# A change to a kernel

A Trainium2 kernel in raw Bass. Each change is traced through the code before it is run; then its result is given, and at the end why.

## The inputs

From the reference program:

~~~python
kernel_name = 'mk_conv_seq_d4_conv_nhwc256_ffa9a0'
~~~

The reference program's inputs, by name, type and shape:

~~~text
x: float32 [2, 64, 64, 256]
L0_conv_Wq: float32 [256, 256]
L0_conv_Wk: float32 [256, 256]
L0_conv_Wv1: float32 [256, 256]
L0_conv_Wv2: float32 [256, 256]
L0_conv_Wo: float32 [256, 256]
L0_conv_ln_agg_g: float32 [256]
L0_conv_ln_agg_b: float32 [256]
L0_conv_W1: float32 [256, 512]
L0_conv_b1: float32 [512]
L0_conv_W2: float32 [512, 256]
L0_conv_b2: float32 [256]
L0_conv_ln_out_g: float32 [256]
L0_conv_ln_out_b: float32 [256]
L1_conv_ln_gamma: float32 [256]
L1_conv_ln_beta: float32 [256]
L1_conv_w_q: float32 [256, 256]
L1_conv_b_q: float32 [256]
L1_conv_w_k: float32 [256, 256]
L1_conv_b_k: float32 [256]
L1_conv_w_v: float32 [256, 256]
L1_conv_b_v: float32 [256]
L1_conv_w_p: float32 [256, 256]
L1_conv_b_p: float32 [256]
L2_conv_Wq: float32 [256, 256]
L2_conv_Wk: float32 [256, 256]
L2_conv_Wv1: float32 [256, 256]
L2_conv_Wv2: float32 [256, 256]
L2_conv_Wo: float32 [256, 256]
L2_conv_ln_agg_g: float32 [256]
L2_conv_ln_agg_b: float32 [256]
L2_conv_W1: float32 [256, 512]
L2_conv_b1: float32 [512]
L2_conv_W2: float32 [512, 256]
L2_conv_b2: float32 [256]
L2_conv_ln_out_g: float32 [256]
L2_conv_ln_out_b: float32 [256]
L3_conv_kernel: float32 [3, 3, 256]
~~~

## The kernel

This version passes the check below. Parts that the changes do not touch are left out, as marked.

~~~python
from contextlib import ExitStack
import numpy as np
import concourse.bass as bass
from concourse import mybir
F32 = mybir.dt.float32
F32R = mybir.dt.float32r
ALU = mybir.AluOpType
ACT = mybir.ActivationFunctionType
AX_X = mybir.AxisListType.X
AX_XY = mybir.AxisListType.XY
P = 128
B, N, E, H = 2, 64, 256, 8
D = E // H
KC = E // P
F = 2 * E
FC = F // P
R = P // D
BANK = 512
PAIRS = N // 2
GROUPS = N // 4
HD = 5
HPOOL = H - HD
CU = 16
REGIONS = E // 64
EPS_TRI = 1e-5
EPS_GLOBAL = 1e-3
TOK = N * N
KT = TOK // P
CHUNK = TOK // BANK
class Step:
    def __init__(self, half, odd, per=2):
        self.half, self.odd, self.per = half, odd, per
    def __add__(self, k):
        return Step(self.half, self.odd + k, self.per)
    def __sub__(self, k):
        return self + -k
    @property
    def slot(self):
        return self.odd % 2
    @property
    def pair(self):
        return self.half + self.odd // 2
    @property
    def number(self):
        return self.half * self.per + self.odd
CREDIT = 96
def after(step, per=1, nth=None):
    return step.number * per + (per if nth is None else nth) + CREDIT
def slot_after(step, dmas=1):
    return (step.pair + 1) * (16 * dmas) + CREDIT
def quarter(sems, n):
    return list(sems)[n::4]
def credit_share(eng, sems, n):
    for sem in quarter(sems, n):
        eng.sem_inc(sem, CREDIT)
# ... lines 56 to 88 left out
def inverse_root(eng, lib, variance, root, to, tmp, sem, step):
    lib.reciprocal(to, root).then_inc(sem, 1)
    eng.wait_ge(sem, after(step, 5, 1))
    lib.tensor_tensor(tmp, to, to, ALU.mult).then_inc(sem, 1)
# ... lines 93 to 97 left out
    lib.tensor_tensor(to, to, tmp, ALU.mult).then_inc(sem, 1)
    eng.wait_ge(sem, after(step, 5))
def high_part(lib, to, of):
    return lib.tensor_copy(to, of)
def triangle_layer(nc, consts, x, w, out, name):
    with ExitStack() as ctx:
        def sb(what, shape):
            return ctx.enter_context(nc.sbuf_tensor(f"{name}_{what}", shape, F32))
        def sem(what):
            return ctx.enter_context(nc.semaphore(f"{name}_{what}"))
        psum = ctx.enter_context(nc.psum_tensor(f"{name}_psum", [P, 8, BANK], F32))
        eye = consts["eye"][:, :]
        wv1, wo = sb("wv1", [P, KC, E]), sb("wo", [P, REGIONS, E])
        w1, w2 = sb("w1", [P, KC, F]), sb("w2", [P, FC, E])
        agg_g, agg_b, b1 = sb("agg_g", [P, KC]), sb("agg_b", [P, KC]), sb("b1", [P, FC])
        out_g, out_b, b2 = sb("out_g", [P, E]), sb("out_b", [P, E]), sb("b2", [P, KC])
        row_mask = sb("row_mask", [P, 2])
        v2 = sb("v2", [P, E, N])
        scores = sb("scores", [P, R * N, N])
# ... lines 117 to 145 stand in the diff
        stats1, stats2 = small[:, 48:54], small[:, 54:60]
        root, near, rstd, shift = (small[:, 60 + 2 * k:62 + 2 * k] for k in range(4))
        eps = small[:, 70:71]
        x_toks = x.rearrange("b (s i) j c -> b s (i j) c", i=2)
        x_cols = x.rearrange("b r (s j) c -> b s j r c", j=2)
# ... lines 151 to 158 stand in the diff
                 "probs_ready", "a_mm", "a_copy", "d_ready", "p_ready", "unit_mm",
                 "o_copy", "wo_mm", "h0_ready", "stats1", "mean1", "stats2",
                 "mean2", "root", "rstd", "hn_ready", "hT_mm", "hT_copy", "w1_mm",
                 "relu_ready", "w2_mm", "on_ready", "scaled", "out_ready", "out_stored",
                 "settled", "sp_settled")
        s = {k: sem(k) for k in names}
        with nc.Block() as block:
            @block.gpsimd
            def _(pool):
                credit_share(pool, s.values(), 0)
            @block.scalar
            def _(act):
                credit_share(act, s.values(), 1)
            @block.sync
            def _(sp):
                credit_share(sp, s.values(), 2)
            @block.vector
            def _(dve):
                credit_share(dve, s.values(), 3)
                for i in range(2):
                    ins = nc.vector.tensor_reduce(row_mask[:, i:i + 1],
                                                  eye.rearrange("p (g i q) -> p i g q", g=4, i=2)[:, i], AX_XY, ALU.add)
                ins.then_inc(mask_made, 1)
# ... lines 182 to 197 stand in the diff
                s_psum = psum[:, 4:8, 0:E]
                @block.sync
                def _(sp):
                    def load(g, i):
                        sp.wait_ge(s["xT_mm"], after(g - 2))
                        for t in range(2):
                            sp.dma_start(x_row[g.slot][:, t, :],
                                         x_toks[bass.ds(b, 1), bass.ds(i * 2 + t, 1)].rearrange("a s p c -> p (a s c)")
                                         ).then_inc(rows_in[g.slot], 16)
                            for j in range(2):
                                sp.dma_start(x_col[g.slot][N * j:N * j + N, t, :],
                                             x_cols[bass.ds(b, 1), bass.ds(i * 2 + t, 1), j].rearrange("a s r c -> r (a s c)")
                                             ).then_inc(cols_in[g.slot], 16)
                    def load_weights(sp):
                        for dst, src in ((wv1, w["Wv1"]), (w1, w["W1"]), (w2, w["W2"])):
                            sp.dma_start(dst[:, :, :], src.rearrange("(k p) n -> p k n", p=P)).then_inc(weights_in, 16)
                        wo_rows = w["Wo"].rearrange("(k q g) n -> g q k n", k=REGIONS, g=4)
                        for g in range(4):
                            for i in range(2):
                                rows = slice(32 * g + 16 * i, 32 * g + 16 * i + 16)
                                sp.dma_start(wo[rows, :, :], wo_rows[g]).then_inc(weights_in, 16)
                        for dst, src in ((agg_g, w["ln_agg_g"]), (agg_b, w["ln_agg_b"]), (b1, w["b1"]), (b2, w["b2"])):
                            sp.dma_start(dst[:, :], src.rearrange("(k p) -> p k", p=P), allow_slow_non_contiguous=True).then_inc(weights_in, 16)
                        for dst, src in ((out_g, w["ln_out_g"]), (out_b, w["ln_out_b"])):
                            sp.dma_start(dst[:, :], src.rearrange("(a n) -> a n", a=1).to_broadcast([P, E])).then_inc(weights_in, 16)
# ... lines 223 to 229 stand in the diff
                        for u in range(2):
                            load(Step(half + i, 2 + u), i * 2 + 2 + u)
                    sp.wait_ge(weights_in, (b + 1) * (16 * WEIGHTS))
# ... lines 233 to 350 stand in the diff
            ND, NPL = len(ORDINAL["D"]), len(ORDINAL["P"])
            LOW = P
            LAST_LOW = ORDINAL["D"][LOW // CU - 1]
            A, OW, T, V, Y, X, Z = (0, 1), 2, 3, 4, 5, 6, 7
            HALF = PAIRS // 2
            moments = psum[:, X, E:E + 4]
            mean_of, var_of = (moments.rearrange("p (a b) -> p b a", b=2)[:, k] for k in range(2))
            tmp1, tmp2 = (psum[:, X, E + 4 + 2 * k:E + 6 + 2 * k] for k in range(2))
            h0 = psum[:, Y, 0:E]
            def first_channel(u):
                e = UNITS[u]
                return (0 if e == "D" else HD * D) + ORDINAL[e].index(u) * CU
# ... lines 363 to 374 left out
            def single_steps(eng, body):
                first = b * PAIRS
                def straight(n):
                    body(Step(first, n, 1), n + 1 < PAIRS, 0 <= n < PAIRS, 0 <= n - 1 < PAIRS,
# ... lines 379 to 381 left out
                with eng.Fori(2, PAIRS - 2) as n:
                    body(Step(first + n, 0, 1), True, True, True, True, n)
                for n in range(PAIRS - 2, PAIRS + 2):
                    straight(n)
            def after_root(n, nth=5, per=5):
                return (n.number + b - 1) * per + nth + CREDIT
# ... lines 388 to 394 left out
            with nc.Block() as block:
                @block.sync
                def _(sp):
                    def load_pair(m, i):
                        sp.wait_ge(s["pairT_mm"], after(m - 1))
                        sp.dma_start(x_pair, x_toks[bass.ds(b, 1), bass.ds(i, 1)].rearrange("a s p c -> p (a s c)")
                                     ).then_inc(s["pair_in"], 16)
                    def load_res(m, i):
                        sp.wait_ge(s["h0_ready"], after(m - 1))
                        sp.dma_start(x_res, x_toks[bass.ds(b, 1), bass.ds(i, 1)].rearrange("a s p c -> p (a s c)")
                                     ).then_inc(s["res_in"], 16)
                    def store(m, i):
                        sp.wait_ge(s["out_ready"], after(m))
                        sp.dma_start(out_toks[bass.ds(b, 1), bass.ds(i, 1)].rearrange("a s p c -> p (a s c)"),
                                     on).then_inc(s["out_stored"], 16)
# ... lines 410 to 427 left out
                def _(pe):
                    def unit(n, u):
                        if UNITS[u] == "D":
                            k = ORDINAL["D"].index(u)
                            pe.wait_ge(s["d_ready"], after(n, ND, k + 1))
                            src = prod_d[k % 2]
                        else:
                            k = ORDINAL["P"].index(u)
                            pe.wait_ge(s["p_ready"], after(n, NPL, k + 1))
                            src = prod_p[k % 2]
# ... lines 438 to 442 left out
                        for at_ in range(CU):
                            c = first_channel(u) + at_
                            region, g = c // N, c % 4
                            mm = nc.tensor.matmul(psum[32 * g:32 * g + 32, OW, region * N:region * N + N],
                                                  v1_diag[:, c * 32:c * 32 + 32], src[:, at_ * N:at_ * N + N],
                                                  start=(u == 0 and at_ < 4), stop=(u == NU - 1 and at_ >= CU - 4),
                                                  skip_group_check=True)
                        mm.then_inc(s["unit_mm"], 1)
                    def body(n, prep, units, dense, last, i):
                        nxt, prv, old = n + 1, n - 1, n - 2
# ... lines 453 to 455 left out
                        if dense:
                            pe.wait_ge(s["o_copy"], after(prv))
                            pe.wait_ge(s["hT_copy"], after(prv - 1))
                            for k in range(REGIONS):
# ... lines 460 to 501 left out
                        if dense:
                            pe.wait_ge(s["hn_ready"], after(prv))
# ... lines 504 to 509 left out
                        if dense:
                            pe.wait_ge(s["hT_copy"], after(prv))
                            pe.wait_ge(s["relu_ready"], after(prv - 1))
# ... lines 513 to 524 left out
                def _(act):
                    def body(n, prep, units, dense, last, i):
                        nxt, prv, old = n + 1, n - 1, n - 2
                        if last:
                            act.wait_ge(s["w1_mm"], after(old))
                            act.wait_ge(s["w2_mm"], after(old - 1))
                            for f in range(FC):
                                ins = nc.scalar.activation(reluT[:, f * P:f * P + P], psum[:, Z, f * P:f * P + P],
                                                           ACT.Relu, bias=b1[:, f:f + 1])
                            ins.then_inc(s["relu_ready"], 1)
                        if prep:
                            act.wait_ge(s["a_copy"], after(nxt - 1))
                            for c in range(2 * R):
                                r, ii = divmod(c, 2)
                                ins = nc.scalar.activation(
# ... lines 540 to 543 left out
                            ins.then_inc(s["exp_ready"], 1)
                        if dense or last:
                            if dense:
                                act.wait_ge(s["mean1"], after(prv))
# ... lines 548 to 550 left out
                        if prep:
                            act.wait_ge(s["pairT_mm"], after(nxt))
                            act.wait_ge(s["v1_mm"], after(nxt - 1))
                            nc.scalar.activation(x_pairT, psum[:, V, 0:E], ACT.Copy).then_inc(s["pairT_copy"], 1)
                        if dense:
                            act.wait_ge(s["rstd"], after_root(n, 5))
                            act.wait_ge(s["hT_mm"], after(prv - 1))
# ... lines 558 to 571 left out
                        if dense:
                            act.wait_ge(s["hT_mm"], after(prv))
                            act.wait_ge(s["w2_mm"], after(prv - 1))
                            for k in range(KC):
                                ins = nc.scalar.activation(hT[:, k * P:k * P + P], psum[:, Y, k * P:k * P + P], ACT.Identity,
                                                           bias=agg_b[:, k:k + 1], scale=agg_g[:, k:k + 1])
                            ins.then_inc(s["hT_copy"], 1)
                        if prep:
                            act.wait_ge(s["v1_mm"], after(nxt))
                            act.wait_ge(s["v1_diag_zero"], b + 1 + CREDIT)
                            act.wait_ge(s["unit_mm"], after(nxt - 1, NU, LAST_LOW + 1))
                            put_v1(0).then_inc(s["v1_low"], 1)
                        if units:
                            act.wait_ge(s["unit_mm"], after(n, NU))
                            act.wait_ge(s["wo_mm"], after(n - 1))
                            for ii in range(2):
                                ins = nc.scalar.activation(o_sb[:, :, ii, :],
                                                           psum[:, OW, 0:E].rearrange("p (k j) -> p k j", k=REGIONS),
                                                           ACT.Copy, scale=row_mask[:, ii:ii + 1])
                            ins.then_inc(s["o_copy"], 1)
# ... lines 592 to 594 left out
                    def put_v1(upper):
                        for ii in range(2):
                            rows = slice(N * ii, N * ii + N)
                            first = v1_diag[rows, LOW * 32 * upper + 16 * ii:]
                            to = bass.AP(first.tensor, first.offset,
                                         [list(first.ap[0]), [64 * 32, 2], [4 * 32 + 1, 16], [32, 4]])
                            ins = nc.scalar.activation(to, psum[rows, V, E + LOW * upper:E + LOW * upper + LOW].rearrange(
# ... lines 602 to 605 left out
                def _(dve):
# ... lines 607 to 614 left out
                    def body(n, prep, units, dense, last, i):
                        nxt, prv, old = n + 1, n - 1, n - 2
                        if isinstance(i, int) and i == -1:
                            nc.vector.memset(psum[:, X, E:E + 8], 1.0).then_inc(s["small_set"], 1)
                            nc.vector.memset(eps, EPS_TRI).then_inc(s["small_set"], 1)
                            dve.wait_ge(s["small_set"], b * 2 + 2 + CREDIT)
# ... lines 621 to 623 left out
                        if dense:
                            dve.wait_ge(s["wo_mm"], after(prv))
                            dve.wait_ge(s["res_in"], slot_after_each(prv))
                            dve.wait_ge(s["hT_mm"], after(prv - 1))
                            nc.vector.tensor_tensor(h0, h0, x_res, ALU.add).then_inc(s["h0_ready"], 1)
# ... lines 629 to 640 left out
                        if dense:
                            dve.wait_ge(s["h0_ready"], after(prv))
# ... lines 643 to 646 left out
                        if dense:
                            dve.wait_ge(s["stats1"], after(prv))
# ... lines 649 to 657 left out
                        if dense or last:
# ... lines 659 to 665 left out
                            dve.wait_ge(s["hn_ready"], after(prv - 1))
# ... lines 667 to 674 left out
                    nc.vector.tensor_tensor(b1[:, :], b1[:, :], psum[:, Z, 0:FC], ALU.subtract).then_inc(b1_made, 1)
# ... lines 676 to 680 left out
                def _(pool):
# ... lines 682 to 690 left out
                    def body(n, prep, units, dense, last, i):
                        old = n - 2
                        if isinstance(i, int) and i == -1:
                            nc.gpsimd.memset(v1_diag, 0.0).then_inc(s["v1_diag_zero"], 1)
                        if units:
                            for u in range(0, 6):
                                unit(n, u)
                        if last:
                            pool.wait_ge(s["on_ready"], after(old))
                            nc.gpsimd.tensor_tensor(on, on, out_g[:, :], ALU.mult).then_inc(s["scaled"], 1)
                            pool.wait_ge(s["scaled"], after(old))
                            nc.gpsimd.tensor_tensor(on, on, out_b[:, :], ALU.add
                                                    ).then_inc(s["out_ready"], 1)
                    pair_steps(pool, body)
        clear(nc, [weights_in, mask_made, b1_mm, b1_made, b_made, *s.values()])
def global_layer(nc, consts, x, w, xn_dram, q_dram, out):
# ... lines 707 to 710 left out
    with ExitStack() as ctx:
        def sb(what, shape, dtype=F32):
            return ctx.enter_context(nc.sbuf_tensor(f"global_{what}", shape, dtype))
        def sem(what):
            return ctx.enter_context(nc.semaphore(f"global_{what}"))
        psum = ctx.enter_context(nc.psum_tensor("global_psum", [P, 8, BANK], F32))
        eye = consts["eye"][:, :]
        wq, wk, wv, wp = (sb(k, [P, KC, E]) for k in ("wq", "wk", "wv", "wp"))
# ... lines 719 to 726 left out
        work = sb("work", [P, 10816])
        at = [0]
        def part(n):
            at[0] += n
            return work[:, at[0] - n:at[0]]
# ... lines 732 to 739 left out
        at[0] = 0
        rows = [part(TOK) for _ in range(2)]
        qT = [part(KC * P).rearrange("p (k n) -> p k n", k=KC) for _ in range(2)]
# ... lines 743 to 764 left out
        with nc.Block() as block:
            @block.sync
            def _(sp):
                n = 0
                for dst, src in ((wq, w["w_q"]), (wk, w["w_k"]), (wv, w["w_v"]), (wp, w["w_p"])):
                    sp.dma_start(dst[:, :, :], src.rearrange("(k p) n -> p k n", p=P)).then_inc(weights_in, 16)
                    n += 1
                for dst, src in ((bq, w["b_q"]), (bk, w["b_k"]), (bv, w["b_v"])):
                    sp.dma_start(dst[:, :], src.rearrange("(k p) -> p k", p=P), allow_slow_non_contiguous=True).then_inc(weights_in, 16)
                    n += 1
                for dst, src in ((gamma, w["ln_gamma"]), (beta, w["ln_beta"]), (bp, w["b_p"])):
                    sp.dma_start(dst[:, :], src.rearrange("(a n) -> a n", a=1).to_broadcast([P, E])).then_inc(weights_in, 16)
# ... lines 777 to 805 left out
            def _(dve):
# ... lines 807 to 811 left out
                nc.vector.tensor_copy(wv[:, :, :], psum[:, 1, :].rearrange("p (k n) -> p k n", k=KC)).then_inc(fold_copy, 1)
# ... lines 813 to 817 left out
        with nc.Fori(0, B) as b:
# ... lines 819 to 827 left out
            with nc.Block() as block:
                @block.sync
                def _(sp):
# ... lines 831 to 834 left out
                    def store(g, i):
# ... lines 836 to 838 left out
                        sp.wait_ge(s["q_copy"], after(g, KC))
# ... lines 840 to 857 left out
                def _(dve):
                    def norm(g):
                        dve.wait_ge(x_loaded[g.slot], slot_after(g))
                        dve.wait_ge(s["centred"], after(g - 1, T4))
                        for t in range(T4):
                            ins = nc.vector.bn_stats(stats[:, 6 * t:6 * t + 6], x_in[g.slot][:, t, :])
                        ins.then_inc(s["stats"], 1)
                        dve.wait_ge(s["stats"], after(g))
                        settle(dve, s["settled"])
                        for t in range(T4):
                            ins = nc.vector.bn_aggr(mv[:, 2 * t:2 * t + 2], stats[:, 6 * t:6 * t + 6])
                        ins.then_inc(s["mean"], 1)
# ... lines 870 to 875 left out
                        for t in range(T4):
                            nc.vector.tensor_scalar(centred[:, t, :], x_in[g.slot][:, t, :], mv[:, 2 * t:2 * t + 1],
                                                    rstd[:, t:t + 1], ALU.subtract, ALU.mult).then_inc(s["centred"], 1)
                    def body(g, i, norms, ahead, now):
                        if norms:
                            norm(g + 2)
                        if now:
                            keys, tiles = bass.ds(i * BANK, BANK), bass.ds(i * T4, T4)
                            dve.wait_ge(s["k_sum"], after(g, KC))
                            high_part(nc.vector, k_high[:, :, keys], k_sum).then_inc(s["k_high"], 1)
                            dve.wait_ge(s["v_mm"], after(g))
                            v_psum = psum[:, 6:8, :].rearrange("p a (t c) -> p (a t) c", c=E)
                            high_part(nc.vector, v_high[:, tiles, :], v_psum).then_inc(s["v_high"], 1)
                            dve.wait_ge(s["v_high"], after(g))
                            nc.vector.tensor_tensor(v_low[:, tiles, :], v_psum, v_high[:, tiles, :].bitcast(F32), ALU.subtract
                                                    ).then_inc(s["v_low"], 1)
# ... lines 892 to 894 left out
                    def body(g, i, low):
                        pool.wait_ge(s["centred"], after(g, T4))
                        pool.wait_ge(xn_stored[(g - 2).slot], slot_after(g - 2))
                        pool.wait_ge(s["xT_mm"], after(g - 2))
                        nc.gpsimd.tensor_tensor(xn[g.slot], centred, gamma[:, :].unsqueeze(1).to_broadcast([P, T4, E]),
                                                ALU.mult).then_inc(s["scaled"], 1)
                        pool.wait_ge(s["scaled"], after(g))
                        nc.gpsimd.tensor_tensor(xn[g.slot], xn[g.slot], beta[:, :].unsqueeze(1).to_broadcast([P, T4, E]),
                                                ALU.add).then_inc(s["xn_ready"], 1)
                        if low:
                            split(g - 2, i - 2)
# ... lines 906 to 919 left out
                def _(pe):
                    def project(to, wt, g):
                        for m in range(KC):
                            for k in range(KC):
                                mm = nc.tensor.matmul(psum[:, to + m, :], wt[:, k, m * P:m * P + P], xnT[g.slot][:, k, :],
                                                      start=(k == 0), stop=(k == KC - 1))
                        return mm
# ... lines 927 to 951 left out
                    def body(g, i, norms, ahead, now):
                        if now:
                            act.wait_ge(s["q_mm"], after(g))
                            act.wait_ge(q_stored[(g - 2).slot], slot_after(g - 2, KC))
                            for k in range(KC):
                                nc.scalar.activation(qT_out[g.slot][:, k, :], psum[:, 2 + k, :], ACT.Identity,
                                                     bias=bq[:, k:k + 1]).then_inc(s["q_copy"], 1)
                        if norms:
                            act.wait_ge(s["variance"], after(g + 2))
                            nc.scalar.activation(root, variance, ACT.Sqrt).then_inc(s["root"], 1)
                        if now:
                            act.wait_ge(s["k_mm"], after(g))
                            act.wait_ge(s["k_low"], after(g - 1))
                            for k in range(KC):
                                nc.scalar.activation(k_sum[:, k, :], psum[:, 4 + k, :], ACT.Identity,
                                                     bias=bk[:, k:k + 1]).then_inc(s["k_sum"], 1)
                        if ahead:
                            act.wait_ge(s["xT_mm"], after(g + 1))
                            act.wait_ge(s["v_mm"], after(g - 1))
                            for k in range(KC):
                                nc.scalar.activation(xnT[(g + 1).slot][:, k, :], psum[:, k, :], ACT.Copy).then_inc(s["xT_copy"], 1)
# ... lines 973 to 987 left out
            with nc.Block() as block:
# ... lines 989 to 1022 left out
                def _(pe):
                    def body(n, scores, probs, dense, i):
                        nxt, prv = n + 1, n - 1
# ... lines 1026 to 1066 left out
                def _(act):
                    def body(n, scores, probs, dense, i):
                        nxt, prv = n + 1, n - 1
                        for c in range(CHUNK):
                            if scores:
                                act.wait_ge(s["scores_mm"], after(nxt, CHUNK, c + 1))
                                if c == 0:
                                    act.wait_ge(s["pT_mm"], after(nxt - 2, CHUNK))
                                nc.scalar.activation(rows[nxt.slot][:, c * BANK:(c + 1) * BANK], psum[:, SB[c % 2], :],
                                                     ACT.Copy).then_inc(s["scores_copy"], 1)
                        if scores:
                            act.wait_ge(s["neg_max"], after(nxt))
                            for e in range(EXPS):
                                part_ = rows[nxt.slot][:, e * (TOK // EXPS):(e + 1) * (TOK // EXPS)]
                                nc.scalar.activation(part_, part_, ACT.Exp, bias=neg_max[nxt.slot], scale=scale,
                                                     accum_out=sums[nxt.slot][:, e:e + 1]).then_inc(s["exp_ready"], 1)
                    tile_steps(act, body)
                @block.vector
                def _(dve):
# ... lines 1086 to 1092 left out
                    def body(n, scores, probs, dense, i):
                        nxt, prv = n + 1, n - 1
# ... lines 1095 to 1108 left out
                        for at_, op in enumerate(ORDER):
                            what, c = op[0], int(op[1:])
# ... lines 1111 to 1148 left out
def conv_layer(nc, consts, x, taps, out):
    G = N // 8
    NP = N + 2
    with ExitStack() as ctx:
        def sb(what, shape):
            return ctx.enter_context(nc.sbuf_tensor(f"conv_{what}", shape, F32))
        def sem(what):
            return ctx.enter_context(nc.semaphore(f"conv_{what}"))
        psum = ctx.enter_context(nc.psum_tensor("conv_psum", [P, 8, BANK], F32))
# ... lines 1158 to 1188 left out
        with nc.Fori(0, B) as b:
# ... lines 1190 to 1198 left out
            with nc.Block() as block:
# ... lines 1200 to 1221 left out
                def _(pe):
                    def body(g, i, ahead, now):
# ... lines 1224 to 1232 left out
                        if now:
# ... lines 1234 to 1236 left out
                            for t in range(4):
                                for k in range(KC):
                                    to = psum[:, 4 + 2 * g.slot + t // 2, (t % 2) * E + k * P:(t % 2) * E + k * P + P]
# ... lines 1240 to 1248 left out
                    def body(g, i, ahead, now):
                        if now:
                            act.wait_ge(s["image_copy"], rows_in(g, i))
                            act.wait_ge(s["back_mm"], after(g - 2))
                            for q, (dy, dx) in enumerate(PROD):
                                for k in range(KC):
                                    nc.scalar.activation(prod[g.slot][:, q, k, :].rearrange("p (r c) -> p r c", c=N),
                                                         img[:, k, bass.ds(i * 8 + dy, 8), dx:dx + N], ACT.Copy,
                                                         scale=tap[:, k, dy * 3 + dx:dy * 3 + dx + 1]).then_inc(s["products"], 1)
                        if ahead:
                            nxt = g + 2
                            act.wait_ge(s["xT_mm"], after(nxt))
                            for k in range(KC):
                                nc.scalar.activation(img[:, k, bass.ds((i + 2) * 8 + 1, 8), 1:N + 1],
                                                     psum[:, 2 * nxt.slot + k, :].rearrange("p (r c) -> p r c", c=N), ACT.Copy
                                                     ).then_inc(s["image_copy"], 1)
                        if now and (not isinstance(i, int) or i > 0):
                            send(g - 1)
# ... lines 1267 to 1275 left out
                def _(dve):
                    def body(g, i, ahead, now):
                        if now:
                            dve.wait_ge(s["image_copy"], rows_in(g, i))
                            dve.wait_ge(s["back_mm"], after(g - 2))
                            for a, (dy, dx) in enumerate(SUMS):
                                for k in range(KC):
                                    to = acc[g.slot][:, k, :].rearrange("p (r c) -> p r c", c=N)
                                    plus = img[:, k, bass.ds(i * 8 + 1, 8), 1:N + 1] if a == 0 else to
                                    if a:
                                        dve.wait_ge(s["summed"], after(g, NS, (a - 1) * KC + k + 1))
                                    nc.vector.scalar_tensor_tensor(
                                        out=to, in0=img[:, k, bass.ds(i * 8 + dy, 8), dx:dx + N],
                                        scalar=tap[:, k, dy * 3 + dx:dy * 3 + dx + 1], in1=plus,
                                        op0=ALU.mult, op1=ALU.add).then_inc(s["summed"], 1)
# ... lines 1291 to 1293 left out
    q_dram = nc.dram_tensor("qT", (B, KC, P, TOK), F32).ap()
# ... lines 1295 to 1325 left out
~~~

## The check

Each version is built for the chip and then run in the instruction-level simulator with its race detector on. The run must end, and the outputs must be finite and agree with the reference within bounds. A version can fail by a data race, a semaphore race, a deadlock, NaN or inf, wrong values, a read of memory that it has not written, or a refusal by the build. The simulator fills memory that was never written with NaN and refuses most reads of bytes that still belong to an earlier tile. The race detector takes semaphore waits and drains, with what follows from them, as order. Queue order serves between TensorE's matmuls and transposes, except in the row-tile case below; on another engine it does not order a compute instruction's write after an earlier compute instruction's read, whatever the distance. It also counts as data races, when nothing orders them, two engines on one PSUM bank and 32-partition quadrant, reads included; two matmuls from different row tiles of one tiling mode into one bank and quadrant; and two Pool instructions in which different Q7 cores both read or both write the same 16 partitions, the cores being counted from each operand's start partition. A wait on an engine's compute instruction covers its earlier compute instructions. Most reads of SBUF or PSUM bytes last written under another tensor's name are refused, padding included.

## Change 1, to the kernel above

~~~diff
--- before.py
+++ after.py
@@ -117,29 +117,6 @@
         scores_i = scores[:, :, :].rearrange("p (r i) l -> p r i l", r=R)
         neg_max = sb("neg_max", [P, R * N])[:, :]
         neg_max_i = neg_max.rearrange("p (r i) -> p r i", r=R)
-        work = sb("work", [P, 15744])
-        at = [0]
-        def part(n):
-            at[0] += n
-            assert at[0] <= 15744
-            return work[:, at[0] - n:at[0]]
-        x_row = [part(2 * E).rearrange("p (t c) -> p t c", t=2) for _ in range(2)]
-        x_col = [part(2 * E).rearrange("p (t c) -> p t c", t=2) for _ in range(2)]
-        rowT = part(KC * 2 * P).rearrange("p (k n) -> p k n", k=KC)
-        colT = [part(KC * 4 * N).rearrange("p (k n) -> p k n", k=KC) for _ in range(2)]
-        kT = [part(2 * 2 * P).rearrange("p (t n) -> p t n", t=2) for _ in range(2)]
-        qT = [part(2 * 2 * P).rearrange("p (t n) -> p t n", t=2) for _ in range(2)]
-        wq, wk, wv2 = (part(KC * E).rearrange("p (k n) -> p k n", k=KC) for _ in range(3))
-        group_max = part(R * N)
-        at[0] = 0
-        v1_diag = part(E * 32)
-        prod_d = [part(CU * N) for _ in range(2)]
-        prod_p = [part(CU * N) for _ in range(2)]
-        a_sb = [part(HPOOL * N) for _ in range(2)]
-        probs = part(2 * R * N)
-        x_pair, x_res, x_pairT, hn, hT, on = (part(E) for _ in range(6))
-        o_sb = part(REGIONS * P).rearrange("p (k i j) -> p k i j", k=REGIONS, i=2)
-        reluT = part(F)
         small = sb("small", [P, 80])
         sums = [small[:, 16 + 8 * k:24 + 8 * k] for k in range(2)]
         inv = small[:, 40:48]
@@ -151,8 +128,8 @@
         out_toks = out.rearrange("b (s i) j c -> b s (i j) c", i=2)
         weights_in, mask_made, b1_mm, b1_made, b_made = (sem(k) for k in ("weights_in", "mask_made", "b1_mm", "b1_made", "b_made"))
         WEIGHTS = 17
-        names = ("qkv_in", "rows_in0", "rows_in1", "cols_in0", "cols_in1", "xT_mm", "rowT_copy",
-                 "colT_copy", "v2_mm", "v2_copy", "qk_mm", "kT_copy", "q_copy",
+        names = ("qkv_in", "rows_in0", "rows_in1", "cols_in0", "cols_in1", "w_high", "w_low", "xT_mm", "row_high",
+                 "row_low", "col_high", "col_low", "v2_mm", "v2_copy", "q_mm", "k_mm", "kT_copy", "q_copy",
                  "scores_mm", "scores_copy", "group_max", "maxima",
                  "pair_in", "res_in", "v1_diag_zero", "small_set", "pairT_mm",
                  "pairT_copy", "v1_mm", "v1_low", "v1_high", "exp_ready", "inv_ready",
@@ -182,16 +159,30 @@
                 dve.wait_ge(mask_made, 1)
         rows_in, cols_in = (s["rows_in0"], s["rows_in1"]), (s["cols_in0"], s["cols_in1"])
         with nc.Fori(0, B) as b:
+            first = ExitStack()
+            def tile(what, shape, dtype=F32):
+                return first.enter_context(nc.sbuf_tensor(f"{name}_{what}", shape, dtype))
+            x_row = [tile(f"x_row{k}", [P, 2, E]) for k in range(2)]
+            x_col = [tile(f"x_col{k}", [P, 2, E]) for k in range(2)]
+            kT = [tile(f"kT{k}", [P, 2, 2 * P]) for k in range(2)]
+            qT = [tile(f"qT{k}", [P, 2, 2 * P])[:, :, :] for k in range(2)]
+            wq, wk, wv2 = (tile(what, [P, KC, E]) for what in ("wq", "wk", "wv2"))
+            wq_high, wk_high, wv2_high, wq_low, wk_low, wv2_low = (
+                tile(f"{what}_{part}", [P, KC, E], F32R) for part in ("high", "low") for what in ("wq", "wk", "wv2"))
+            row_high, row_low, col_high, col_low = (
+                [tile(f"{what}{k}", [P, KC, E], F32R)[:, :, :] for k in range(2)] for what in ("row_high", "row_low", "col_high", "col_low"))
+            group_max = tile("group_max", [P, R * N])[:, :]
             def group_steps(eng, body):
                 half = b * (GROUPS // 2)
-                body(Step(half, -1), None)
-                for g in range(2):
-                    body(Step(half, g), (0, g))
+                body(Step(half, -1), 0, True, False, False, False)
+                body(Step(half, 0), 0, True, True, False, False)
+                body(Step(half, 1), 1, True, True, True, False)
                 with eng.Fori(0, GROUPS // 2 - 2) as i:
                     for u in range(2):
-                        body(Step(half + i, 2 + u), (i, 2 + u))
-                for g in (GROUPS - 2, GROUPS - 1):
-                    body(Step(half, g), (0, g))
+                        body(Step(half + i, 2 + u), i * 2 + 2 + u, True, True, True, True)
+                body(Step(half, GROUPS - 2), GROUPS - 2, True, True, True, True)
+                body(Step(half, GROUPS - 1), GROUPS - 1, False, True, True, True)
+                body(Step(half, GROUPS), GROUPS, False, False, True, True)
             with nc.Block() as block:
                 t_bank, qk_bank = (0, 1), (2, 3)
                 v2_psum = psum[:, 4, :].rearrange("p (a n) -> p a n", a=2)
@@ -223,7 +214,7 @@
                     half = b * (GROUPS // 2)
                     load(Step(half, 0), 0)
                     for dst, src in ((wq, w["Wq"]), (wk, w["Wk"]), (wv2, w["Wv2"])):
-                        sp.dma_start(dst, src.rearrange("(k p) n -> p k n", p=P)).then_inc(s["qkv_in"], 16)
+                        sp.dma_start(dst[:, :, :], src.rearrange("(k p) n -> p k n", p=P)).then_inc(s["qkv_in"], 16)
                     load(Step(half, 1), 1)
                     load_weights(sp)
                     with sp.Fori(0, GROUPS // 2 - 1) as i:
@@ -233,118 +224,159 @@
                     settle(sp, s["sp_settled"])
                 @block.tensor
                 def _(pe):
-                    def body(g, where):
-                        nxt = g + 1
-                        if where is None or g.odd < GROUPS - 1:
+                    def project(bank, wt, xt):
+                        for t in range(2):
+                            for k in range(KC):
+                                for at_, (wp, xp) in enumerate(((0, 0), (0, 1), (1, 0))):
+                                    mm = nc.tensor.matmul(psum[:, bank, t * 2 * P:(t + 1) * 2 * P],
+                                                          wt[wp][:, k, t * P:t * P + P], xt[xp][:, k],
+                                                          start=(k == 0 and at_ == 0), stop=(k == KC - 1 and at_ == 2))
+                        return mm
+                    def body(g, i, ahead, now, score, most):
+                        nxt, prv = g + 1, g - 1
+                        if now:
+                            if isinstance(i, int) and i == 0:
+                                pe.wait_ge(s["w_high"], b + 1 + CREDIT)
+                                pe.wait_ge(s["w_low"], b + 1 + CREDIT)
+                            pe.wait_ge(s["col_high"], after(g))
+                            pe.wait_ge(s["col_low"], after(g))
+                            pe.wait_ge(s["scores_copy"], after(g - 2))
+                            xc, wv = (col_high[g.slot], col_low[g.slot]), (wv2_high, wv2_low)
+                            for a in range(2):
+                                for k in range(KC):
+                                    for at_, (xp, wp) in enumerate(((0, 0), (0, 1), (1, 0))):
+                                        mm = nc.tensor.matmul(v2_psum[:, a, :], xc[xp][:, k, a * P:(a + 1) * P], wv[wp][:, k, :],
+                                                              start=(k == 0 and at_ == 0), stop=(k == KC - 1 and at_ == 2))
+                            mm.then_inc(s["v2_mm"], 1)
+                        if ahead:
                             pe.wait_ge(rows_in[nxt.slot], slot_after(nxt, 2))
                             pe.wait_ge(cols_in[nxt.slot], slot_after(nxt, 4))
-                            pe.wait_ge(s["rowT_copy"], after(nxt - 1))
-                            pe.wait_ge(s["colT_copy"], after(nxt - 1))
+                            pe.wait_ge(s["row_low"], after(g))
+                            pe.wait_ge(s["col_low"], after(g))
                             for bank, src in ((t_bank[0], x_row[nxt.slot]), (t_bank[1], x_col[nxt.slot])):
                                 for k in range(KC):
                                     for t in range(2):
                                         c = (k * 2 + t) * P
                                         mm = nc.tensor.transpose(psum[:, bank, c:c + P], src[:, t, k * P:k * P + P], eye)
                             mm.then_inc(s["xT_mm"], 1)
-                        if where is not None:
-                            pe.wait_ge(s["scores_copy"], after(g - 1))
-                            for a in range(2):
-                                for k in range(KC):
-                                    mm = nc.tensor.matmul(v2_psum[:, a, :], colT[g.slot][:, k, a * P:(a + 1) * P],
-                                                          wv2[:, k, :], start=(k == 0), stop=(k == KC - 1))
-                            mm.then_inc(s["v2_mm"], 1)
-                        if where is None or g.odd < GROUPS - 1:
-                            if where is None:
-                                pe.wait_ge(s["qkv_in"], (b + 1) * 48 + CREDIT)
-                            pe.wait_ge(s["rowT_copy"], after(nxt))
-                            pe.wait_ge(s["colT_copy"], after(nxt))
-                            pe.wait_ge(s["kT_copy"], after(nxt - 1))
-                            pe.wait_ge(s["q_copy"], after(nxt - 1))
-                            for bank, wt, src in ((qk_bank[0], wq, colT[nxt.slot]),
-                                                  (qk_bank[1], wk, rowT[:, :, :])):
-                                for t in range(2):
-                                    for k in range(KC):
-                                        mm = nc.tensor.matmul(psum[:, bank, t * 2 * P:(t + 1) * 2 * P],
-                                                              wt[:, k, t * P:t * P + P], src[:, k],
-                                                              start=(k == 0), stop=(k == KC - 1))
-                            mm.then_inc(s["qk_mm"], 1)
-                        if where is not None:
-                            pe.wait_ge(s["kT_copy"], after(g))
-                            pe.wait_ge(s["q_copy"], after(g))
-                            pe.wait_ge(s["v2_copy"], after(g))
+                        if now:
+                            pe.wait_ge(s["q_copy"], after(prv))
+                            project(qk_bank[0], (wq_high[:, :, :], wq_low[:, :, :]), (col_high[g.slot], col_low[g.slot])
+                                    ).then_inc(s["q_mm"], 1)
+                        if score:
+                            if now:
+                                pe.wait_ge(s["v2_copy"], after(g))
+                            pe.wait_ge(s["kT_copy"], after(prv))
+                            pe.wait_ge(s["q_copy"], after(prv))
+                            pe.wait_ge(s["scores_copy"], after(prv - 1))
                             for l in range(4):
                                 for r in range(R):
                                     for t in range(2):
                                         rows = slice(D * r, D * r + D)
                                         mm = nc.tensor.matmul(s_psum[N * t:N * t + N, r, l * N:l * N + N],
-                                                              kT[g.slot][rows, t, l * N:l * N + N],
-                                                              qT[g.slot][rows, t, l * N:l * N + N],
+                                                              kT[prv.slot][rows, t, l * N:l * N + N],
+                                                              qT[prv.slot][rows, t, l * N:l * N + N],
                                                               start=True, stop=True, tile_position=(D * r, N * t))
                             mm.then_inc(s["scores_mm"], 1)
+                        if now:
+                            pe.wait_ge(s["kT_copy"], after(prv))
+                            pe.wait_ge(s["row_high"], after(g))
+                            pe.wait_ge(s["row_low"], after(g))
+                            project(qk_bank[1], (wk_high[:, :, :], wk_low[:, :, :]), (row_high[g.slot], row_low[g.slot])
+                                    ).then_inc(s["k_mm"], 1)
                     group_steps(pe, body)
                 @block.scalar
                 def _(act):
-                    def body(g, where):
-                        nxt = g + 1
-                        if where is None or g.odd < GROUPS - 1:
-                            act.wait_ge(s["xT_mm"], after(nxt))
-                            act.wait_ge(s["qk_mm"], after(nxt - 1))
-                            nc.scalar.activation(rowT[:, :, :], psum[:, t_bank[0], :].rearrange("p (k n) -> p k n", k=KC),
-                                                 ACT.Copy).then_inc(s["rowT_copy"], 1)
-                        if where is not None:
-                            i, u = where
+                    act.wait_ge(s["qkv_in"], (b + 1) * 48 + CREDIT)
+                    for to, of in ((wv2_high, wv2), (wq_high, wq), (wk_high, wk)):
+                        ins = nc.scalar.activation(to[:, :, :], of[:, :, :], ACT.Copy)
+                    ins.then_inc(s["w_high"], 1)
+                    def body(g, i, ahead, now, score, most):
+                        nxt, prv = g + 1, g - 1
+                        if now:
                             act.wait_ge(s["v2_mm"], after(g))
                             for odd in range(2):
                                 of = v2_psum[N * odd:N * odd + N, :, :]
                                 for twice in range(2):
                                     rows = slice(N * twice, N * twice + N)
-                                    to = v2[rows, :, bass.ds((i * 2 + u) * 4, 4)].rearrange("p n (a b) -> p b n a", b=2)[:, odd]
+                                    to = v2[rows, :, bass.ds(i * 4, 4)].rearrange("p n (a b) -> p b n a", b=2)[:, odd]
                                     ins = nc.scalar.activation(to, of.rearrange("p a n -> p n a"), ACT.Copy)
                             ins.then_inc(s["v2_copy"], 1)
-                        if where is None or g.odd < GROUPS - 1:
-                            act.wait_ge(s["qk_mm"], after(nxt))
-                            act.wait_ge(s["scores_mm"], after(nxt - 2))
-                            nc.scalar.activation(kT[nxt.slot][:, :, :],
+                        if ahead:
+                            act.wait_ge(s["xT_mm"], after(nxt))
+                            act.wait_ge(s["k_mm"], after(prv))
+                            nc.scalar.activation(row_high[nxt.slot], psum[:, t_bank[0], :].rearrange("p (k n) -> p k n", k=KC),
+                                                 ACT.Copy).then_inc(s["row_high"], 1)
+                        if score:
+                            act.wait_ge(s["scores_mm"], after(prv))
+                            nc.scalar.activation(scores_i[:, :, :, bass.ds((i - 1) * 4, 4)],
+                                                 s_psum.rearrange("p r (l i) -> p r i l", l=4), ACT.Copy
+                                                 ).then_inc(s["scores_copy"], 1)
+                        if now:
+                            act.wait_ge(s["k_mm"], after(g))
+                            act.wait_ge(s["scores_mm"], after(g - 2))
+                            nc.scalar.activation(kT[g.slot][:, :, :],
                                                  psum[:, qk_bank[1], :].rearrange("p (t n) -> p t n", t=2),
                                                  ACT.Copy).then_inc(s["kT_copy"], 1)
-                        if where is not None:
-                            act.wait_ge(s["scores_mm"], after(g))
-                            nc.scalar.activation(scores_i[:, :, :, bass.ds((i * 2 + u) * 4, 4)],
-                                                 s_psum.rearrange("p r (l i) -> p r i l", l=4), ACT.Copy
-                                                 ).then_inc(s["scores_copy"], 1)
                     group_steps(act, body)
                 @block.vector
                 def _(dve):
-                    def body(g, where):
-                        nxt = g + 1
-                        if where is None or g.odd < GROUPS - 1:
+                    def body(g, i, ahead, now, score, most):
+                        nxt, prv = g + 1, g - 1
+                        if ahead:
                             dve.wait_ge(s["xT_mm"], after(nxt))
-                            dve.wait_ge(s["v2_mm"], after(nxt - 2))
-                            nc.vector.tensor_copy(colT[nxt.slot], psum[:, t_bank[1], :].rearrange("p (k n) -> p k n", k=KC)
-                                                  ).then_inc(s["colT_copy"], 1)
-                        if where is not None and where[1] > 0:
-                            max_over_l(g - 1, where[0], where[1] - 1)
-                        if where is None or g.odd < GROUPS - 1:
-                            dve.wait_ge(s["qk_mm"], after(nxt))
-                            dve.wait_ge(s["scores_mm"], after(nxt - 2))
-                            nc.vector.tensor_copy(qT[nxt.slot], psum[:, qk_bank[0], :].rearrange("p (t n) -> p t n", t=2)
+                            dve.wait_ge(s["q_mm"], after(prv))
+                            dve.wait_ge(s["k_mm"], after(prv))
+                            rowT, colT = (psum[:, bank, :].rearrange("p (k n) -> p k n", k=KC) for bank in t_bank)
+                            high_part(nc.vector, col_high[nxt.slot], colT).then_inc(s["col_high"], 1)
+                            dve.wait_ge(s["col_high"], after(nxt))
+                            nc.vector.tensor_tensor(col_low[nxt.slot], colT, col_high[nxt.slot].bitcast(F32), ALU.subtract
+                                                    ).then_inc(s["col_low"], 1)
+                            dve.wait_ge(s["row_high"], after(nxt))
+                            nc.vector.tensor_tensor(row_low[nxt.slot], rowT, row_high[nxt.slot].bitcast(F32), ALU.subtract
+                                                    ).then_inc(s["row_low"], 1)
+                        if most:
+                            max_over_l(g - 2, i - 2)
+                        if now:
+                            dve.wait_ge(s["q_mm"], after(g))
+                            dve.wait_ge(s["scores_mm"], after(g - 2))
+                            nc.vector.tensor_copy(qT[g.slot], psum[:, qk_bank[0], :].rearrange("p (t n) -> p t n", t=2)
                                                   ).then_inc(s["q_copy"], 1)
-                    def max_over_l(g, i, u):
+                    def max_over_l(g, i):
                         dve.wait_ge(s["scores_copy"], after(g))
                         dve.wait_ge(s["maxima"], after_maxima(g - 1))
-                        nc.vector.tensor_reduce(group_max, scores[:, :, bass.ds((i * 2 + u) * 4, 4)], AX_X, ALU.max
+                        nc.vector.tensor_reduce(group_max, scores[:, :, bass.ds(i * 4, 4)], AX_X, ALU.max
                                                 ).then_inc(s["group_max"], 1)
                         dve.wait_ge(s["group_max"], after(g))
                         nc.vector.tensor_tensor(neg_max, neg_max, group_max, ALU.max).then_inc(s["maxima"], 1)
                     def after_maxima(g):
                         return g.number + 2 * b + 2 + CREDIT
                     nc.vector.memset(neg_max, float(np.finfo(np.float32).min)).then_inc(s["maxima"], 1)
+                    dve.wait_ge(s["w_high"], b + 1 + CREDIT)
+                    for to, of, high in ((wv2_low, wv2, wv2_high), (wq_low, wq, wq_high), (wk_low, wk, wk_high)):
+                        ins = nc.vector.tensor_tensor(to[:, :, :], of[:, :, :], high[:, :, :].bitcast(F32), ALU.subtract)
+                    ins.then_inc(s["w_low"], 1)
                     group_steps(dve, body)
                     last = Step(b * (GROUPS // 2), GROUPS - 1)
-                    max_over_l(last, 0, GROUPS - 1)
+                    max_over_l(last, GROUPS - 1)
                     dve.wait_ge(s["maxima"], after_maxima(last))
                     nc.vector.tensor_scalar(neg_max, neg_max, -1.0 / float(np.sqrt(D)), None, ALU.mult
                                             ).then_inc(s["maxima"], 1)
+            first.close()
+            work = sb("work", [P, 15744])
+            at = [0]
+            def part(n):
+                at[0] += n
+                assert at[0] <= 15744
+                return work[:, at[0] - n:at[0]]
+            v1_diag = part(E * 32)
+            prod_d = [part(CU * N) for _ in range(2)]
+            prod_p = [part(CU * N) for _ in range(2)]
+            a_sb = [part(HPOOL * N) for _ in range(2)]
+            probs = part(2 * R * N)
+            x_pair, x_res, x_pairT, hn, hT, on = (part(E) for _ in range(6))
+            o_sb = part(REGIONS * P).rearrange("p (k i j) -> p k i j", k=REGIONS, i=2)
+            reluT = part(F)
             UNITS = "DDDPDPDPDPDDPDPD"
             NU = len(UNITS)
             ORDINAL = {e: [u for u, what in enumerate(UNITS) if what == e] for e in "DP"}
~~~

### Trace

1. Hunks in order.
 - Hunk 1 drops the shared `work` allocation and its views.
 - Hunk 2 replaces `rowT_copy`, `colT_copy`, `qk_mm` by `w_high`, `w_low`, `row_high`, `row_low`, `col_high`, `col_low`, `q_mm`, `k_mm`.
 - Hunk 3 opens `first` inside the batch loop with own tiles (x_row, x_col, kT, qT, weights, F32R high/low tiles, group_max) and gives `group_steps` flags `ahead, now, score, most` for steps -1..16.
 - Hunk 4 changes `dst` to `dst[:, :, :]`.
 - Hunk 5 rewrites the PE, ACT and DVE bodies (banks 0-7), then closes `first` and allocates `work` for the second phase.

2. Space. Second-phase parts: 8192 + 2048 + 2048 + 384 + 512 + 1536 + 512 + 512 = 15744, equal to the assert. First-phase tiles: x 2048, kT/qT 2048, weights 1536, their high/low 3072, row/col 8*512 = 4096, group_max 256: 13056 elements. Printed persistent tensors: 3584 weights, 512 out_g/out_b, 32768 v2 and scores, 256 neg_max, 94 small ones; with work 52958, and about 128 for eye: 53086*4 = 212344 bytes. The Trainium skill gives about 208 KiB = 212992. The peak holds the same tensors as before, since 13056 < 15744 and `first.close()` precedes `sb("work", ...)`. No growth.

3. Does any second-phase read meet bytes last written under a first-phase name? `work` overlays those tiles. The region at risk is offsets 0..13056: v1_diag, prod, a_sb, part of probs. v1_diag is wholly rewritten each batch by `nc.gpsimd.memset(v1_diag, 0.0)`. The others had no first-phase writer in the first 7424 elements of the old layout, so at b=0 the second phase itself had to write them before reading; the code is the same at b=1. The writing lines for prod, a_sb and probs are left out. x_pair begins at 13184 and `on` at 14464, above 13056, so a late output store does not meet the new tiles. Every first-phase tile has a writer: DMA for x and weights, ACT/DVE for the rest.

4. PE order at step g: v2(g), transposes(g+1), q(g), scores(g-1), k(g). Flags: step -1 ahead; 0 ahead, now; 1 adds score; 2..14 all; 15 without ahead; 16 score and most. So xT covers 0..15, v2/q/k 0..15, scores 0..15, max 0..14, and the tail `max_over_l(last, GROUPS - 1)` does 15. Each semaphore moves 16 per batch, matching `number` = 16b+g.

5. Maxima count: memset 1, 16 groups, final scale 1 = 18 per batch. After group g: 18b+g+2; `after_maxima` gives 16b+g+2b+2, equal. For g=0 the wait `after_maxima(g - 1)` is 18b+1, the memset.

6. Deadlock? Step -1: PE transposes x(0), its `after(g)` waits being covered by the credit (96 at b=0). ACT first waits `qkv_in`, which SP issues after load(0) without needing compute. DVE makes w_low after w_high, then col(0), row(0). Step 0: PE v2 needs w_low and col_low(0): both come from DVE before its step 0.
 Middle, g=5: v2(5) needs scores_copy(3) (ACT step 4). xT(6) needs row_low(5) (DVE step 4). ACT v2_copy(5), then row_high(6) needs xT_mm(6), k_mm(4). DVE row_low(6) needs row_high(6). PE q(5) needs q_copy(4); scores(4) needs v2_copy(5), kT_copy(4), made at the end of ACT step 4. k(5) needs row_low(5). DVE then max(3), with scores_copy(3), and q_copy(5). ACT scores_copy(4), kT_copy(5). Every wait points backward.
 Step 16: scores(15) needs kT_copy(15) and q_copy(15), finished in step 15; ACT copies at (16-1)*4 = 60. It ends.

7. PSUM banks. Bank 0: transposes, then ACT `row_high`, then DVE behind `dve.wait_ge(s["row_high"], after(nxt))`; the next transposes wait row_low, col_low. Thus ACT and DVE never share it unordered. Bank 1: DVE only, same release. Bank 2: `pe.wait_ge(s["q_copy"], after(prv))`. Bank 3: `pe.wait_ge(s["kT_copy"], after(prv))`.
 Bank 4 carries both v2 and scores r=0. v2(g) waits scores_copy(g-2), the last scores written there; scores(g-1) waits v2_copy(g). Score row tiles keep one bank each through index r.

8. Could a high/low slot be overwritten too early? At step g slot (g+1)%2 held g-1. col_high and col_low were read by v2(g-1) and q(g-1); DVE waits `q_mm` after(prv), and v2 precedes it on PE. DVE's own earlier read of col_high is ordered too, as v2(g-1) waited for col_low(g-1). row_high: ACT waits k_mm(g-1), which itself waited row_low(g-1), so DVE's read is covered. row_low: DVE waits k_mm(prv). kT and qT wait scores_mm(g-2). x_row/x_col loads wait xT_mm(g-2). All close.

9. Does PE see finished weights? `ins.then_inc(s["w_high"], 1)` sits on the last ACT copy and covers the earlier two. DVE waits it, and PE waits both at i==0. The raw weights use a full total, 48 for three DMAs, before the first read; DVE inherits that order through w_high. Refill at b=1 comes after both blocks; the old layout already loaded x_row and x_col over v1_diag at that boundary.

10. Values and legality. Product pairs are (high,high), (high,low), (low,high), with start only on the first of six and stop on the last. Bank 4's second half starts after the first group ends, so clearing bits harms nothing: the Trainium skill says first_mm clears bits, not data. Outputs are 256 fp32 wide, two per bank. Operands of each product are both F32R; the subtracts take one PSUM input and one SBUF input, as the VectorE rule in the Trainium skill requires. Only low*low is dropped; the global layer uses the same high/low splitting. The comprehension's order (part outer, what inner) matches the unpacked names.

11. Indices: v2 at `i * 4` with i = 2i'+2+u equals the old `(i*2+u)*4`. The score target `(i - 1) * 4` belongs to group g-1, whose kT/qT use prv.slot; max uses i-2 with g-2.

12. No fault survives. The riskiest new access is the bank 4 turn between v2 and the delayed scores, closed by `pe.wait_ge(s["scores_copy"], after(g - 2))` and `pe.wait_ge(s["v2_copy"], after(g))`. Residual doubt lies in the SBUF overlay across batches and the builder's handling of a tensor allocated inside the loop. The forecast is a pass.

Verdict before the run: it passes the check (chance of passing: 85 in 100).

### Result

The version failed with a data race.

~~~text
PsumBankConflict: PSUM bank conflict (core 0): PE WRITE(tri0_psum) and the earlier Activation READ(tri0_psum) both use PSUM bank 4, partitions 0-31, and nothing orders them: the earlier instruction is Activation instruction #6 and engine PE is only synchronized with Activation instructions through #4.
Prior Instruction I-1037 : ACT Activation out=[dt.float32@tri0_v2_set+1048576:[[16384, 64], [64, 256], [2, 2]]] in=[dt.float32@tri0_psum_set+2048:[[4096, 64], [1, 256], [256, 2]], 0, 1, 0] func=ActivationFunctionType.Copy 
Current Instruction I-470 :  PE Matmult wait:S[tri0_scores_copy]>=R[PE_tmp_390] out=[dt.float32@tri0_psum_set+2048:[[4096, 128], [1, 256]]] in=[dt.float32r@tri0_wv2_high_set:[[512, 128], [1, 256]], dt.float32r@tri0_col_high1_set:[[512, 128], [1, 128]]] start_tensor_calc=True stop_tensor_calc=False tile_size=(128, 128) tile_position=(0, 0) 
~~~

## Trying a fix

The write is a v2 matmul, from `wv2_high` and `col_high1`, whose last wait is `scores_copy`. The earlier read is Activation #6, a `v2_copy` activation from bank 4. At step 1, v2(1) waits `scores_copy` for group -1, already covered by credit or the last batch. `score` is False at step 0, so `pe.wait_ge(s["v2_copy"], after(g))` has not run. `col_high(1)` and `col_low(1)` do not need `v2_copy(0)`, so PE knows ACT only through #4, likely `row_high(0)`. From step 2, the previous step's score section supplies the wait. The change's `after(g - 2)` before v2 thus lost the start. PE needs `v2_copy` of `prv` before v2; waiting there serves every step, while the scores wait stays necessary. Banks 0 to 3 already await their readers.

~~~diff
--- before.py
+++ after.py
@@ -242,4 +242,5 @@
                             pe.wait_ge(s["col_low"], after(g))
                             pe.wait_ge(s["scores_copy"], after(g - 2))
+                            pe.wait_ge(s["v2_copy"], after(prv))
                             xc, wv = (col_high[g.slot], col_low[g.slot]), (wv2_high, wv2_low)
                             for a in range(2):
~~~

The new wait puts all four `v2_copy` activations of the previous group before v2. At step 0 its count is 96 plus 16 per finished batch, already reached; at step 1 ACT needs only v2(0), so no cycle arises. No space or increment changes. The remaining risk is a second fault hidden behind this early stop, chiefly the SBUF overlay across batches, the build, or numerical bounds. Chance of passing: 86 in 100.

The patched version passed the check.

The run confirms that one `v2_copy` wait before v2 clears the message and that nothing else in the check was hidden behind it; the patched version was not run on a chip. The patch cures the fault. From step 2 the count is already reached, so it adds order only at step 1, where v2(1) can no longer overlap v2_copy(0), as one bank requires. The high/low split and the delayed scores stay.

## Why change 1 failed

The rule comes from the message and the Trainium skill's page on PSUM: two engines that access one bank and quadrant need an order between them, and by that page a collision on a chip returns wrong data. Here v2(0) could also be overwritten before it is copied out. Whether that window opens in practice was not run.

Before the change, `pe.wait_ge(s["scores_copy"], after(g - 1))` stood before v2. ACT issues `scores_copy`(g-1) after its v2_copy(g-1), and a wait on an engine's compute instruction covers its earlier compute instructions.

The trace in hindsight. Step 7 went wrong: "v2(g) waits scores_copy(g-2), the last scores written there; scores(g-1) waits v2_copy(g)". It tested v2 against scores but never v2(g) against v2_copy(g-1). Step 4 already had score starting at step 1, so at step 0 the wait under `if score:` is skipped; running g=1 would have shown it. Step 12 then named the same pair of waits as closing the bank 4 turn.

Smaller slips: step 2's small tensors sum to 92, not 94, giving 212336 bytes; and in step 4 not every semaphore moves 16 per batch (`qkv_in` 48, `maxima` 18, `w_high` 1). In step 10 only the row and column subtracts take one PSUM and one SBUF input; the three weight subtracts read two SBUF inputs, which the rule of at most one PSUM input also allows.

To carry over. When a software-pipelining change delays a consumer and loosens a wait from g-1 to g-2, recheck every other reader that the old wait covered, at the first steps where a guard such as `if score:` skips its replacement.
